# A change to a kernel

A Trainium2 kernel in raw Bass. Each change is traced through the code before it is run; then its result is given, and at the end why.

## The inputs

From the reference program:

~~~python
kernel_name = 'mk_decoder_preln_d1_seqx_r8_652bb2'
~~~

The reference program's inputs, by name, type and shape:

~~~text
x: float32 [16, 128, 128]
ctx_1024: float32 [16, 128, 128]
L0_attn_W_in: float32 [812, 128]
L0_attn_dt_bias: float32 [4]
L0_attn_B_norm_w: float32 [128]
L0_attn_C_norm_w: float32 [128]
L0_attn_B_bias: float32 [4, 128]
L0_attn_C_bias: float32 [4, 128]
L0_attn_D_param: float32 [4]
L0_attn_out_norm_w: float32 [256]
L0_attn_W_out: float32 [128, 256]
L0_xattn_W_Q: float32 [16, 128, 8]
L0_xattn_W_K: float32 [16, 128, 8]
L0_xattn_W_V: float32 [16, 128, 8]
L0_xattn_g_w: float32 [128, 128]
L0_xattn_g_b: float32 [128]
L0_xattn_out_w: float32 [128, 128]
L0_xattn_out_b: float32 [128]
L0_ffn_w1: float32 [512, 128]
L0_ffn_conv_w: float32 [512, 1, 3]
L0_ffn_conv_b: float32 [512]
L0_ffn_w2: float32 [128, 512]
~~~

## The kernel

This version passes the check below. Parts that the changes do not touch are left out, as marked.

~~~python
from contextlib import ExitStack
import numpy as np
import concourse.bass as bass
from concourse import mybir
F32 = mybir.dt.float32
BF16 = mybir.dt.bfloat16
ALU = mybir.AluOpType
ACT = mybir.ActivationFunctionType
AX = mybir.AxisListType
B, S, D = 16, 128, 128
QUAD = 4
NQ = B // QUAD
H = 4
HD = 64
DI = H * HD
# ... lines 16 to 26 left out
def bass_decoder_block(nc, a, out):
    with ExitStack() as ctx:
# ... lines 29 to 34 left out
        zv = sb("zv", [128, B, 2 * DI])
        bcs = sb("bcs", [128, B, 2 * D + SM])
        w_big = sb("w_big", [128, 2 * DI])
# ... lines 38 to 79 left out
        junk2 = sb("junk2", [128, QUAD, DI])
# ... lines 81 to 102 left out
        vc = sb("vc", [128, B, DI])
# ... lines 104 to 131 left out
        dv = y = zv[:, :, DI:2 * DI]
# ... lines 133 to 140 left out
        half = QUAD * DI
        bflat = bcs[...].rearrange("p n c -> p (n c)")
        th = bflat[:, 0:half].rearrange("p (b i) -> p b i", b=QUAD)
        sz = zv[:, :, 0:DI]
        yg = bflat[:, half:half + 2 * DI].rearrange("p (b i) -> p b i", b=2)
        ygT = bflat[:, half + 2 * DI:2 * half].rearrange("p (b i s) -> p b i s", b=2, i=2)
# ... lines 147 to 158 left out
        xdT = zv[...].rearrange("p n i -> p (n i)")[:, 0:B * S].rearrange("p (n s) -> p n s", n=B)
# ... lines 160 to 165 left out
        names = """
            ang_psum bb_ready bc_sq bc_std bcn_ready bcs_psum bcs_ready bias_psum big_psum
            blocks_zero c_ready cen_ready const_psum const_ready cos_ready csq_ready cumT_psum
            cumT_ready cum_psum cumb_ready dcoef_ready dec_ready decay_psum dot_ready dots_ready
# ... lines 170 to 177 left out
            sz_ready th_ready tp_tanh vbd_ready vc_ready w0_loaded w1_loaded w2_loaded w_abs w_sum
# ... lines 179 to 195 left out
        def held(eng, semaphore, value, first):
            if not first:
                eng.wait_ge(semaphore, value)
# ... lines 199 to 241 left out
        def _(gp):
# ... lines 243 to 276 left out
            def scale_values(g, first):
                for b in range(QUAD):
                    n = QUAD * g + b
                    if b == 0 and first:
                        gp.wait_ge(s["c_ready"], 1)
                        gp.wait_ge(s["dcoef_ready"], 1)
                        gp.wait_ge(s["zv_ready"], B)
                    v4 = zv[:, n, DI:2 * DI].rearrange("p (h u) -> p h u", h=H)
# ... lines 285 to 341 left out
                    gp.wait_ge(s["rn_ready"], n + 1)
                    held(gp, s["rgT_psum"], n - 3, first)
                    gp.tensor_tensor(rg[:, b, :], rn[:, b % 2, :], gate[:, n, :], ALU.mult).then_inc(s["rg_ready"], 1)
                    held(gp, s["x2_ready"], n - 3, first)
                    gp.tensor_tensor(xb[:, b, :], x[:, n, :], o_b[:, :], ALU.add).then_inc(s["xb_ready"], 1)
            quads(gp, gated)
        @block.scalar
        def _(act):
            act.wait_ge(s["ln_mv"], 1)
            act.wait_ge(s["eps_ready"], 1)
            act.activation(std[:, 0, :], mv[:, 0, :, 1], ACT.Sqrt, bias=eps[:, 0:1]).then_inc(s["ln_std"], 1)
            act.wait_ge(s["extra_psum"], 1)
            act.activation(w_bcs[:, C1:CG], bank[6][:, 0:2 * H], ACT.Copy).then_inc(s["extra_ready"], 1)
            act.wait_ge(s["const_psum"], 1)
            act.activation(hbc[:, :], bank[7][:, 0:H], ACT.Copy).then_inc(s["const_ready"], 1)
            def xnT_copy(n, b, first):
                act.wait_ge(s["xnT_psum"], n + 1)
                held(act, s["bcs_psum"], n - 3, first)
                held(act, s["xnT_kept"], n - 3, first)
                act.activation(xnT[:, b, :], bank[b % 2][:, 0:S], ACT.Copy).then_inc(s["xnT_ready"], 1)
            def bc_squares(n, b, first):
                act.wait_ge(s["bcs_ready"], n + 1)
                held(act, s["bc_sq"], 2 * n - 6, first)
                act.activation(junk[:, b, 0, :], bcs[:, n, CB:CB + D], ACT.Square,
                               accum_out=ssq[:, n, 0:1]).then_inc(s["bc_sq"], 1)
                act.activation(junk[:, b, 1, :], bcs[:, n, CC:CC + D], ACT.Square,
                               accum_out=ssq[:, n, 1:2]).then_inc(s["bc_sq"], 1)
            def project_start():
                for b in range(QUAD):
                    xnT_copy(b, b, True)
            def project(g, first, last):
                for b in range(QUAD):
                    n = QUAD * g + b
                    if not last:
                        xnT_copy(n + QUAD, b, False)
                    bc_squares(n, b, first)
            skewed(act, project_start, project)
            act.wait_ge(s["bc_sq"], 2 * B)
            act.activation(bcstd[:, :, :], ssq[:, :, :], ACT.Sqrt, bias=eps[:, 0:1], scale=1.0 / D).then_inc(s["bc_std"], 1)
            act.wait_ge(s["sp_u"], 1)
            act.activation(sp[1][...], sp[0][...], ACT.Abs).then_inc(s["sp_abs"], 1)
            act.wait_ge(s["sp_abs"], 1)
            act.activation(sp[2][...], sp[1][...], ACT.Exp, scale=-1.0).then_inc(s["sp_exp"], 1)
            act.activation(tp[...], bcs[:, :, CT:CT + H], ACT.Tanh, scale=0.5).then_inc(s["tp_tanh"], 1)
            def gate_and_values(g, first):
                for b in range(QUAD):
                    n = QUAD * g + b
                    act.wait_ge(s["big_psum"], n + 1)
                    act.activation(zv[:, n, :], bank[4 + b % 2][:, :], ACT.Copy).then_inc(s["zv_ready"], 1)
            quads(act, gate_and_values)
            act.wait_ge(s["pr_ready"], 1)
            act.activation(ph[5][...], ph[4][...], ACT.Abs).then_inc(s["pr_abs"], 1)
            act.activation(feat[:, :, ROT:2 * ROT], ph[4][...], ACT.Sin).then_inc(s["sin_ready"], 1)
            act.wait_ge(s["pr_abs"], 1)
            act.activation(feat[:, :, 0:ROT], ph[5][...], ACT.Sin, bias=eps[:, 1:2], scale=-1.0).then_inc(s["cos_ready"], 1)
            for i in range(2):
                act.wait_ge(s["cumT_psum"], i + 1)
                act.activation(cumT[:, 8 * i:8 * i + 8, :].rearrange("p n s -> p (n s)"),
                               bank[2 + i][0:12, :].bitcast(BF16), ACT.Copy).then_inc(s["cumT_ready"], 1)
            for i in range(NQ):
                act.wait_ge(s["featT_psum"], i + 1)
                act.activation(featT[:, QUAD * i:QUAD * i + QUAD, :].rearrange("p n s -> p (n s)"),
                               bank[4 + i][0:NF, :], ACT.Copy).then_inc(s["featT_ready"], 1)
            def turned(g, first):
                for b in range(QUAD):
                    n = QUAD * g + b
                    act.wait_ge(s["rotT_psum"], n + 1)
                    act.activation(rotT[:, :, n, :], bank[b % 2][:, 0:2 * S].rearrange("p (k s) -> p k s", k=2),
                                   ACT.Copy).then_inc(s["rotT_ready"], 1)
            quads(act, turned)
            def turned_values(n, b):
                act.wait_ge(s["ygT_psum"], n + 1)
                due(act, s["o_psum"], n - 1)
                act.activation(ygT[:, b % 2].rearrange("p i s -> p (i s)"), bank[0][:, 0:2 * S], ACT.Copy)\
                    .then_inc(s["ygT_ready"], 1)
            def out_kept(n):
                act.wait_ge(s["o_psum"], n + 1)
                act.activation(osum[:, n, :], bank[1][:, 0:D], ACT.Copy).then_inc(s["o_kept"], 1)
            def y_norm(g):
                act.wait_ge(s["y_sq"], QUAD * g + QUAD)
                act.activation(ystd[:, bass.ds(QUAD * g, QUAD)], ssy[:, bass.ds(QUAD * g, QUAD)], ACT.Sqrt,
                               bias=eps[:, 0:1], scale=1.0 / DI).then_inc(s["y_std"], 1)
# ... lines 424 to 429 stand in the diff
                        act.wait_ge(s["decay_psum"], n + 1)
                        held(act, s["wgt_ready"], n - 1, first and i < 2)
                        act.activation(dec[:, i % 2].rearrange("p h t -> p (h t)"), bank[4 + i % 2][:, :],
                                       ACT.Exp).then_inc(s["dec_ready"], 1)
                    if i >= 1:
                        act.wait_ge(s["y_ready"], 2 * n)
                        held(act, s["y_sq"], n - 4, first)
                        act.activation(junk2[:, i - 1, :], y[:, n - 1, :], ACT.Square, accum_out=ssy[:, bass.ds(n - 1, 1)])\
                            .then_inc(s["y_sq"], 1)
                    if i < QUAD:
                        if begun(n - 2):
# ... lines 441 to 448 stand in the diff
                    turned_values(n - 2, n)
                out_kept(n - 3)
            y_norm(NQ - 1)
            act.wait_ge(s["ln_mv"], 2)
            act.activation(std[:, 1, :], mv[:, 1, :, 1], ACT.Sqrt, bias=eps[:, 0:1]).then_inc(s["ln_std"], 1)
            def xn2T_copy(n, b, first):
                act.wait_ge(s["xn2T_psum"], n + 1)
                held(act, s["qg_psum"], n - 3, first)
                act.activation(xnT[:, b, :], bank[0][:, 0:S], ACT.Copy).then_inc(s["xn2T_ready"], 1)
            def gate_values(n, b, first):
                act.wait_ge(s["qk_t"], 2 * n + 2)
                held(act, s["state_psum"], n - 3, first)
                held(act, s["vbd_ready"], 4 * (n - 3), first)
                held(act, s["gb_ready"], n - 3, first)
                act.activation(gv[:, b], bass.AP(bank[2 + b % 2], D, [[512, 128], [2 * D, 2], [1, D]]),
                               ACT.Copy).then_inc(s["gv_ready"], 1)
            def retention_start():
                for i in range(QUAD + 1):
                    if i < QUAD:
                        xn2T_copy(i, i, True)
                    if i >= 1:
                        gate_values(i - 1, i - 1, True)
            def block_operands(n, b, first):
                act.wait_ge(s["qk_ready"], n + 1)
                if first and b == 0:
                    act.wait_ge(s["blocks_zero"], 4)
                held(act, s["state_psum"], n - 1, first and b < 2)
                k_tok, v_tok = (t.rearrange("p (g u) -> p g u", g=4) for t in (qk[:, b, 1, :], gv[:, b, 1, :]))
                for c in range(1, 4):
                    act.activation(kcm[0:32 * c, b % 2, :, c, :], k_tok[0:32 * c], ACT.Copy).then_inc(s["kcm_ready"], 1)
                act.wait_ge(s["qkt_ready"], n + 1)
                held(act, s["sim_psum"], n - 1, first and b < 2)
                k_chan = qkt[:, b % 2, 1, :].rearrange("p (g u) -> p g u", g=4)
                for c in range(4):
                    r = slice(32 * c, 32 * c + 32)
                    act.activation(kbd[r, b % 2, :, c, :], k_chan[r], ACT.Copy).then_inc(s["kbd_ready"], 1)
                held(act, s["out_psum"], n - 1, first and b < 2)
                for c in range(4):
                    r = slice(32 * c, 32 * c + 32)
                    act.activation(vbd[r, b % 2, :, c, :], v_tok[r], ACT.Copy).then_inc(s["vbd_ready"], 1)
            def gate_tanh(n, b, first):
                act.wait_ge(s["gb_ready"], n + 1)
                held(act, s["gate_ready"], n - 3, first)
                act.activation(gth[:, b, :], gb[:, b, :], ACT.Tanh, scale=0.5).then_inc(s["gth_ready"], 1)
            def states(n, b):
                act.wait_ge(s["state_psum"], n + 1)
                for c in range(4):
                    act.activation(mbd[32 * c:32 * c + 32, b % 2, :, c, :],
                                   bass.AP(bank[5], 32 * c * 512, [[512, 32], [128 + 32, 4], [1, 32]]),
                                   ACT.Copy).then_inc(s["mbd_ready"], 1)
            def retention(g, first, last):
                for i in range(QUAD + 1):
                    n = QUAD * g + i
                    if i >= 1:
                        states(n - 1, i - 1)
                    if i < QUAD:
                        if not last:
                            xn2T_copy(n + QUAD, i, False)
                        block_operands(n, i, first)
                        gate_tanh(n, i, first)
                    if i >= 1 and not last:
                        gate_values(n + QUAD - 1, i - 1, False)
            skewed(act, retention_start, retention)
            act.wait_ge(s["gvar_ready"], B)
            act.activation(gstd[...], gvar[...], ACT.Sqrt, bias=eps[:, 0:1], scale=1.0 / XE).then_inc(s["gstd_ready"], 1)
            def retention_out(g, first):
                for b in range(QUAD):
                    n = QUAD * g + b
                    act.wait_ge(s["rgT_psum"], n + 1)
                    held(act, s["xo_psum"], n - 3, first)
                    act.activation(rgT[:, b, :], bank[b % 2][:, 0:S], ACT.Copy).then_inc(s["rgT_ready"], 1)
            quads(act, retention_out)
            act.wait_ge(s["ln_mv"], 3)
            act.activation(std[:, 2, :], mv[:, 2, :, 1], ACT.Sqrt, bias=eps[:, 0:1]).then_inc(s["ln_std"], 1)
            def rounded_in(g, first):
                for b in range(QUAD):
                    act.wait_ge(s["qs_ready"], g + 1)
                    held(act, s["xd_ready"], QUAD * g + b - 3, first)
                    act.activation(xr[:, b, :], x3[:, b, :], ACT.Identity, scale=qs[:, b:b + 1],
                                   bias=eps[:, 2:3]).then_inc(s["xr_ready"], 1)
# ... lines 529 to 537 left out
            def conv_middle(g, c, first):
# ... lines 539 to 541 left out
                act.activation(hcv[:, c].rearrange("p b s -> p (b s)"), bank[2 + c % 2][:, :], ACT.Identity,
                               scale=cw[:, c, 1:2], bias=cw[:, c, 3:4]).then_inc(s["hc_ready"], 1)
            def silu_tanh(g, c, first):
# ... lines 545 to 547 left out
                act.activation(hth[:, c], hcv[:, c], ACT.Tanh, scale=0.5).then_inc(s["hth_ready"], 1)
            def rounded_hidden(n, b, first):
                act.wait_ge(s["h_scale"], n + 1)
                held(act, s["hqT_psum"], n - 1, first and b < 2)
                act.activation(hro[:, b % 2, :], bank[4 + b][:, :], ACT.Identity, scale=hr2[:, b:b + 1],
# ... lines 553 to 576 left out
        def _(ve):
# ... lines 578 to 670 left out
            link(ve.tensor_tensor(hb_row[...], hb_row[...], f1, ALU.mult))
            link(ve.tensor_tensor(hbs_row[...], hbs_row[...], f2, ALU.mult))
            ve.tensor_tensor(mb[...], hb_row[...], hbs_row[...], ALU.add).then_inc(s["mb_ready"], 1)
            for i in range(2):
                ve.tensor_scalar(w_out[:, i, :], w_out[:, i, :], onw[:, i:i + 1], 0.5, ALU.mult, ALU.mult)\
                    .then_inc(s["wout_ready"], 1)
            ve.wait_ge(s["w2_loaded"], W2)
            ve.tensor_reduce(wab[:, 0:1], w1[...], AX.X, ALU.add, apply_absolute_value=True).then_inc(s["w_abs"], 1)
            ve.tensor_reduce(wab[:, 1:2], w2[...].rearrange("p c d -> p (c d)"), AX.X, ALU.add, apply_absolute_value=True)\
                .then_inc(s["w_abs"], 1)
            ve.wait_ge(s["cum_psum"], 1)
            link(ve.tensor_copy(cum[...], bank[0][:, 0:B * H].rearrange("p (n h) -> p n h", h=H)))
            link(ve.tensor_copy(cumb[:, :, 0, :], cum[...]))
            link(ve.tensor_tensor(cumr[:, 0], cum[...], cumb[:, :, 0, :], ALU.subtract))
            link(ve.tensor_copy(cumb[:, :, 1, :], cumr[:, 0]))
            link(ve.tensor_tensor(cumr[:, 1], cumr[:, 0], cumb[:, :, 1, :], ALU.subtract))
            ve.tensor_copy(cumb[:, :, 2, :], cumr[:, 1]).then_inc(s["cumb_ready"], 1)
            ve.wait_ge(s["shift_psum"], 1)
            link(ve.tensor_copy(sg[5][...], bank[7][:, 0:B * H].rearrange("p (n h) -> p n h", h=H)))
            ve.tensor_tensor(cval[...], sg[3][...], sg[5][...], ALU.add).then_inc(s["c_ready"], 1)
            ve.wait_ge(s["bc_std"], 1)
            link(ve.reciprocal(bcr[...], bcstd[...]))
            def norm_bc(g, first):
                for b in range(QUAD):
                    n = QUAD * g + b
                    held(ve, s["rotT_psum"], n - 3, first)
                    for k in range(2):
                        ve.scalar_tensor_tensor(out=bcn[:, b, k, :], in0=bcs[:, n, k * D:k * D + D],
                                                scalar=bcr[:, n, k:k + 1], in1=nw_row[:, k, :],
                                                op0=ALU.mult, op1=ALU.mult).then_inc(s["bcn_ready"], 1)
                    ve.wait_ge(s["bcn_ready"], 2 * n + 2)
                    if b == 0:
                        held(ve, s["dots_ready"], g, first)
                    ve.tensor_tensor_reduce(pjunk[:, b, :], bcn[:, b, 0, :], bcn[:, b, 1, :], 1.0, 0.0, ALU.mult, ALU.add,
                                            dotq[:, b:b + 1]).then_inc(s["dot_ready"], 1)
                    if first and b == 0:
                        ve.wait_ge(s["sin_ready"], 1)
                    held(ve, s["rot_ready"], 2 * (n - 1), first and b < 2)
                    ve.tensor_tensor(rt2[:, b % 2].rearrange("p k (f r) -> p k f r", f=2),
                                     bcn[:, b, :, 0:2 * ROT].rearrange("p k (f r) -> p k f r", f=2)[:, :, ::-1, :],
                                     feat[:, n, ROT:2 * ROT].unsqueeze(1).unsqueeze(1).broadcast_to([128, 2, 2, ROT]),
                                     ALU.mult).then_inc(s["rot_sin"], 1)
                ve.wait_ge(s["dot_ready"], QUAD * g + QUAD)
                ve.tensor_copy(dot[:, bass.ds(QUAD * g, QUAD)], dotq[...]).then_inc(s["dots_ready"], 1)
            quads(ve, norm_bc)
            ve.wait_ge(s["const_ready"], 1)
            ve.wait_ge(s["dots_ready"], NQ)
            link(ve.tensor_tensor(sg[6][...], bcs[:, :, C1:C1 + H], bcr[:, :, 1:2].broadcast_to([128, B, H]), ALU.mult))
            link(ve.tensor_tensor(sg[7][...], bcs[:, :, C2:C2 + H], bcr[:, :, 0:1].broadcast_to([128, B, H]), ALU.mult))
            link(ve.tensor_tensor(sg[8][...], sg[6][...], sg[7][...], ALU.add))
            link(ve.tensor_tensor(sg[9][...], sg[8][...], dot[:, :].unsqueeze(2).broadcast_to([128, B, H]), ALU.add))
            link(ve.tensor_tensor(sg[10][...], sg[9][...], hbc[:, :].unsqueeze(1).broadcast_to([128, B, H]), ALU.add))
            link(ve.tensor_tensor(sg[11][...], sg[10][...], sg[5][...], ALU.mult))
            ve.tensor_tensor(dcoef[...], dpar[:, :].unsqueeze(1).broadcast_to([128, B, H]), sg[11][...],
                             ALU.subtract).then_inc(s["dcoef_ready"], 1)
            def y_factor(g):
                ve.wait_ge(s["y_std"], g + 1)
                linked(ve.reciprocal(yr[:, bass.ds(QUAD * g, QUAD)], ystd[:, bass.ds(QUAD * g, QUAD)]), s["yr_ready"], g + 1)
            def first_sum(n):
                ve.wait_ge(s["o_kept"], n + 1)
                linked(ve.scalar_tensor_tensor(out=x[:, n, :], in0=osum[:, n, :], scalar=yr[:, bass.ds(n, 1)], in1=x[:, n, :],
                                               op0=ALU.mult, op1=ALU.add), s["x1_ready"], n + 1)
                stats(1, n)
            def core(g, first):
                if first:
                    ve.wait_ge(s["w_sum"], 1)
                    link(ve.tensor_scalar(wme[...], bank[7][:, 0:2], 1.0 / (DH * D), 1e-5, ALU.mult, ALU.max))
                    link(ve.reciprocal(wrc[...], wme[...]))
                    link(ve.tensor_scalar(wsc[...], wme[:, 1:2], 0.5, None, ALU.mult))
                    link(ve.tensor_scalar(w1[...], w1[...], wrc[:, 0:1], MAGIC, ALU.mult, ALU.add))
                    link(ve.tensor_scalar(w1[...], w1[...], MAGIC, 1.0, ALU.subtract, ALU.min))
                    ve.tensor_scalar(w1[...], w1[...], -1.0, wme[:, 0:1], ALU.max, ALU.mult).then_inc(s["w_tern"], 1)
                    link(ve.tensor_scalar(w2[...], w2[...], wrc[:, 1:2], MAGIC, ALU.mult, ALU.add))
                    link(ve.tensor_scalar(w2[...], w2[...], MAGIC, 1.0, ALU.subtract, ALU.min))
                    ve.tensor_scalar(w2b[...], w2[...], -1.0, None, ALU.max).then_inc(s["w_tern"], 1)
                for i in range(2 * H):
                    m = 2 * H * g + i
                    ve.wait_ge(s["bias_psum"], m + 1)
                    if i == 0:
                        ve.wait_ge(s["rotT_ready"], QUAD * g + QUAD)
# ... lines 751 to 756 stand in the diff
                    if i < QUAD:
                        b, n = i, QUAD * g + i
                        ve.wait_ge(s["gram_psum"], n + 1)
                        ve.wait_ge(s["dec_ready"], n + 1)
                        held(ve, s["y_psum"], n - 1, first and b < 2)
                        ve.tensor_tensor(wgt[:, b % 2].rearrange("p h t -> p (h t)"), bank[2 + b % 2][:, :],
                                         dec[:, b % 2].rearrange("p h t -> p (h t)"), ALU.mult).then_inc(s["wgt_ready"], 1)
                    if i >= 1:
                        b, n = i - 1, QUAD * g + i - 1
                        ve.wait_ge(s["y_psum"], n + 1)
                        ve.wait_ge(s["vc_ready"], 2 * n + 2)
                        for c in range(2):
                            ve.tensor_tensor(y[:, n, :].rearrange("p (e u) -> p e u", e=2)[:, :, c * HD:c * HD + HD],
                                             bass.AP(bank[6 + b % 2], c * (128 + HD), [[512, 128], [256, 2], [1, HD]]),
                                             dv[:, n, :].rearrange("p (e u) -> p e u", e=2)[:, :, c * HD:c * HD + HD],
                                             ALU.add).then_inc(s["y_ready"], 1)
                        ve.wait_ge(s["y_ready"], 2 * n + 2)
# ... lines 774 to 786 stand in the diff
                first_sum(n)
            mean_var(1)
            ve.wait_ge(s["w2_loaded"], W2)
            ve.tensor_scalar(w_xo[...], w_xo[...], 0.5, None, ALU.mult).then_inc(s["wxo_ready"], 1)
            recip_std(1)
            def xn2(n, b, first):
                held(ve, s["xn2T_psum"], n - 3, first)
                normed(xn[:, b, :], 1, n).then_inc(s["xn2_ready"], 1)
            def xpos(n, b, first):
                ve.wait_ge(s["kv_psum"], n + 1)
                held(ve, s["qk_ready"], n - 3, first)
                q_k = bass.AP(bank[2 + b % 2], 0, [[512, 128], [2 * D, 2], [1, D]])
                ve.tensor_tensor(qk1[:, b], q_k, xc[...], ALU.mult).then_inc(s["qk_t"], 1)
                ve.tensor_tensor(qk2[:, b].rearrange("p k (e r) -> p k e r", r=2), pair_swapped(bank[2 + b % 2], 0, 2 * D),
                                 xs[...].rearrange("p k (e r) -> p k e r", r=2), ALU.mult).then_inc(s["qk_t"], 1)
            def retention_start():
                for b in range(QUAD):
                    xn2(b, b, True)
                for b in range(QUAD):
                    xpos(b, b, True)
            head_of = hm[:, :].unsqueeze(1).unsqueeze(3).broadcast_to([128, 4, 4, 32])
            def to_channels(n, b, first):
                ve.wait_ge(s["qk_ready"], n + 1)
                held(ve, s["qexp_ready"], n - 1, first and b < 2)
                held(ve, s["kbd_ready"], 4 * (n - 1), first and b < 2)
                ve.transpose(qkt[:, b % 2].rearrange("p k d -> p (k d)"), qk[:, b].rearrange("p k d -> p (k d)"))\
                    .then_inc(s["qkt_ready"], 1)
            def scores(n, b, first):
                ve.wait_ge(s["sim_psum"], n + 1)
                held(ve, s["out_psum"], n - 1, first and b < 2)
                ve.tensor_tensor(sim[:, b % 2].rearrange("p g c u -> p (g c) u"),
                                 bank[(1, 4)[b % 2]][:, :].rearrange("p (g u) -> p g u", u=32),
                                 cmask[:, :].unsqueeze(1).broadcast_to([128, 16, 32]), ALU.mult).then_inc(s["sim_ready"], 1)
            def collect(n, b, first):
                ve.wait_ge(s["out_psum"], n + 1)
                linked(ve.tensor_tensor(ex[:, b % 2], bank[6 + b % 2][:, :].rearrange("p (g c u) -> p g c u", g=4, c=4),
                                        head_of, ALU.mult), s["ex_ready"], n + 1)
                linked(ve.tensor_reduce(hsum[:, b % 2], ex[:, b % 2].rearrange("p g c u -> p g u c"), AX.X, ALU.add),
                       s["hsum_ready"], n + 1)
                held(ve, s["cen_ready"], n - 3, first)
                linked(ve.transpose(ret[:, b, :], hsum[:, b % 2].rearrange("p g u -> p (g u)")), s["ret_ready"], n + 1)
                r3 = ret[:, b, :].rearrange("p (h e) -> p h e", h=XH)
                linked(ve.tensor_reduce(rsum[:, b, :], r3, AX.X, ALU.add), s["rsum_ready"], n + 1)
                ve.scalar_tensor_tensor(out=cen[:, n, :].rearrange("p (h e) -> p h e", h=XH),
                                        in0=rsum[:, b, :].unsqueeze(2).broadcast_to([128, XH, XE]), scalar=-1.0 / XE,
                                        in1=r3, op0=ALU.mult, op1=ALU.add).then_inc(s["cen_ready"], 1)
            def doubled_gate(n, b):
                ve.wait_ge(s["gth_ready"], n + 1)
                ve.scalar_tensor_tensor(out=gate[:, n, :], in0=gth[:, b, :], scalar=1.0, in1=gb[:, b, :],
                                        op0=ALU.add, op1=ALU.mult).then_inc(s["gate_ready"], 1)
            def variance(n, b):
                ve.wait_ge(s["csq_ready"], n + 1)
                ve.tensor_reduce(gvar[:, n, :], csq[:, b, :].rearrange("p (h e) -> p h e", h=XH), AX.X, ALU.add)\
                    .then_inc(s["gvar_ready"], 1)
            def retention(g, first, last):
                for i in range(QUAD + 3):
                    n = QUAD * g + i
                    if i < QUAD:
                        to_channels(n, i, first)
                    if 1 <= i <= QUAD:
                        scores(n - 1, i - 1, first)
                    if i < QUAD and not last:
                        xn2(n + QUAD, i, False)
                    if 1 <= i <= QUAD:
                        doubled_gate(n - 1, i - 1)
                    if 2 <= i < QUAD + 2:
                        collect(n - 2, i - 2, first)
                    if 1 <= i <= QUAD and not last:
                        xpos(n + QUAD - 1, i - 1, False)
                    if i >= 3:
                        variance(n - 3, i - 3)
            skewed(ve, retention_start, retention)
            ve.wait_ge(s["gstd_ready"], 1)
            ve.reciprocal(grs[...], gstd[...]).then_inc(s["grs_ready"], 1)
            def retention_out(g, first):
                for b in range(QUAD):
                    n = QUAD * g + b
                    ve.wait_ge(s["xo_psum"], n + 1)
                    ve.wait_ge(s["xb_ready"], n + 1)
                    linked(ve.tensor_tensor(x[:, n, :], bank[2 + b % 2][:, 0:D], xb[:, b, :], ALU.add), s["x2_ready"], n + 1)
# ... lines 867 to 1203 left out
def constants():
# ... lines 1205 to 1219 left out
    scale = base[None, :] ** ((np.arange(S) - S // 2) / 512.0)[:, None]
# ... lines 1221 to 1224 left out
    for k in range(2):
        sc, dc = (scale, decay) if k == 0 else (1 / scale, 1 / decay)
# ... lines 1227 to 1234 left out
def kernel(**inputs):
# ... lines 1236 to 1244 left out
    w_b, w_c = w_in[2 * DI:2 * DI + D][order], w_in[2 * DI + D:2 * DI + 2 * D][order]
    w_s = w_in[2 * DI + 2 * D:2 * DI + 2 * D + 3 * H]
    w_a = w_in[2 * DI + 2 * D + 3 * H:]
# ... lines 1248 to 1251 left out
    arrays = {
        "x": i["x"], "ctxT": i["ctx_1024"].transpose(2, 0, 1),
        "w_big": w_in[0:2 * DI].T, "w_bc": _np.concatenate([w_b, w_c, w_s]).T, "w_ang": w_a.T,
# ... lines 1255 to 1278 left out
~~~

## The check

Each version is built for the chip and then run in the instruction-level simulator with its race detector on. The run must end, and the outputs must be finite and agree with the reference within bounds. A version can fail by a data race, a semaphore race, a deadlock, NaN or inf, wrong values, a read of memory that it has not written, or a refusal by the build. The simulator fills memory that was never written with NaN and refuses most reads of bytes that still belong to an earlier tile.

## Change 1, to the kernel above

~~~diff
--- before.py
+++ after.py
@@ -424,6 +424,10 @@
             def decays(g, first):
                 if not first:
                     y_norm(g - 1)
+                for b in range(QUAD):
+                    n = QUAD * g + b
+                    held(act, s["sz_ready"], n - 3, first)
+                    act.activation(th[:, b, :], zv[:, n, 0:DI], ACT.Tanh, scale=0.5).then_inc(s["th_ready"], 1)
                 for i in range(QUAD + 1):
                     n = QUAD * g + i
                     if i < QUAD:
@@ -441,8 +445,6 @@
                             turned_values(n - 2, i)
                         if begun(n - 3):
                             out_kept(n - 3)
-                        held(act, s["sz_ready"], n - 3, first)
-                        act.activation(th[:, i, :], zv[:, n, 0:DI], ACT.Tanh, scale=0.5).then_inc(s["th_ready"], 1)
             quads(act, decays)
             for n in range(B, B + 3):
                 if n < B + 2:
@@ -751,6 +753,11 @@
                         held(ve, s["gram_psum"], QUAD * g, first)
                     ve.tensor_tensor(kq[:, i, :, :], bank[i % 4][:, :].rearrange("p (b s) -> p b s", b=QUAD),
                                      rotT[:, i // H, bass.ds(QUAD * g, QUAD), :], ALU.add).then_inc(s["kq_ready"], 1)
+                    if i % 2 == 1:
+                        b, n = i // 2, QUAD * g + i // 2
+                        ve.wait_ge(s["th_ready"], n + 1)
+                        ve.scalar_tensor_tensor(out=sz[:, n, :], in0=th[:, b, :], scalar=1.0, in1=zv[:, n, 0:DI],
+                                                op0=ALU.add, op1=ALU.mult).then_inc(s["sz_ready"], 1)
                 if not first:
                     y_factor(g - 1)
                 for i in range(QUAD + 1):
@@ -774,13 +781,8 @@
                         ve.wait_ge(s["sz_ready"], n + 1)
                         held(ve, s["ygT_psum"], n - 1, first and b < 2)
                         ve.tensor_tensor(yg[:, b % 2, :], y[:, n, :], sz[:, n, :], ALU.mult).then_inc(s["yg_ready"], 1)
-                    if i < QUAD:
-                        b, n = i, QUAD * g + i
-                        ve.wait_ge(s["th_ready"], n + 1)
-                        ve.scalar_tensor_tensor(out=sz[:, n, :], in0=th[:, b, :], scalar=1.0, in1=zv[:, n, 0:DI],
-                                                op0=ALU.add, op1=ALU.mult).then_inc(s["sz_ready"], 1)
-                        if not first:
-                            first_sum(n - QUAD)
+                    if i < QUAD and not first:
+                        first_sum(QUAD * g + i - QUAD)
             quads(ve, core)
             y_factor(NQ - 1)
             for n in range(B - QUAD, B):
~~~

### Trace

1. The diff, hunk by hunk.
 - ACT, start of `decays`: four `Tanh` writes to `th[:, 0..3, :]` per quad, reading `zv[:, n, 0:DI]`, waiting `sz_ready` and incrementing `th_ready`. They now precede every `decay_psum` wait of that quad.
 - ACT, inner loop: the same `Tanh` and its `held` are removed from behind the `Exp` into `dec`.
 - VectorE, kq loop: at i = 1, 3, 5, 7 there is a wait on `th_ready` and a write of `sz[:, n, :]` with `sz_ready` incremented.
 - VectorE, second loop: the old `sz` block is removed. `first_sum(QUAD * g + i - QUAD)` stays.

2. Indices and counts. For g=0 ACT writes n=0..3 and skips the holds, so `th_ready` reaches 4. VectorE at i=1,3,5,7 has n=0,1,2,3 and waits for 1,2,3,4. For g=1, n=4..7, ACT holds `sz_ready` at 1,2,3,4. These are met by quad 0's four writes, so each `th` slot has been read before it is rewritten. For g=3, n=12..15, the holds are 9..12, and `sz_ready` is 12 after quad 2. The counts close, with one producer per semaphore.

3. Operands. `sz = zv[:, :, 0:DI]` is an in-place write of the bytes that `Tanh` read, and `th_ready` n+1 orders the two. `th`, `zv` and `sz` are SBUF tensors at partition 0, so two SBUF inputs in one VectorE op start in the same quadrant. The later `ve.wait_ge(s["sz_ready"], n + 1)` before `yg` still covers the read of `sz`. No space is added.

4. Could the new waits cycle? For quad 0, ACT's `Tanh` writes need only ACT's earlier queue, so the VectorE wait at i=1 is met. For quad 1, ACT first finishes `decays(0)`. Its waits there are on `decay_psum`, `wgt_ready`, `y_ready` up to 8, and `turned_values`/`out_kept` items. VectorE supplies its share in `core(0)`, before the kq loop of quad 1. `y_norm(0)` waits `y_sq` 4, which ACT itself increments. PE's order of the bias and ygT work is left out, so a cycle through PE for g>=1 cannot be settled. The printed lines show none.

5. What memory is `th`? `bflat = bcs[...].rearrange("p n c -> p (n c)")` and `th = bflat[:, 0:half]`, with half = 4*256 = 1024 elements. A `bcs` row is 2*128 + SM = 256 + SM elements. `th[:, 0]` is flat 0..255 and `th[:, 1]` is flat 256..511. `bc_squares` reads `CB:CB + D` and `CC:CC + D`, the two 128-wide parts. The small columns `CT`, `C1` and `C2` lie in the SM part, so for n=0 they begin at or after flat 256 if the two wide parts come first (the constants are left out). Whatever the exact layout, 1024 elements span whole rows of `bcs` for any modest SM, small columns included. So `th` overwrites B/C data and the small columns of the first batches. Every reader of these must be finished first.

6. The readers of `bcs` on printed lines:
 - `bc_squares` and the `tp` Tanh are on ACT, far earlier, and ACT itself waits for `bc_sq` at `2 * B` behind the squares.
 - `norm_bc` on VectorE reads `bcs[:, n, k * D:k * D + D]`.
 - After `norm_bc`, VectorE runs `link(ve.tensor_tensor(sg[6][...], bcs[:, :, C1:C1 + H], ...))` and `link(ve.tensor_tensor(sg[7][...], bcs[:, :, C2:C2 + H], ...))`. Both cover all 16 batches.

7. Is `norm_bc` finished before ACT's first new `Tanh`? Before `decays`, ACT runs `turned`, whose last wait is `rotT_psum` 16. The transposed rotation for n=15 needs `bcn` of n=15 and `rot_sin` for n=15, both from `norm_bc`. VectorE's strict queue and its `bcn_ready` waits put the earlier `bcs` reads before that. The wide reads close on `act.wait_ge(s["rotT_psum"], n + 1)`.

8. Are the `sg[6]` and `sg[7]` reads finished before it? After `rot_sin` for n=15, VectorE still has the wait `dot_ready` 16, the `dot` copy, the wait `const_ready`, the wait `dots_ready` 4, then `sg[6]` and `sg[7]`. `rotT_psum` 16 needs only the rotation operands, which exist before those instructions. ACT's other earlier waits (`cumT_psum`, `featT_psum`, `pr_ready`, `big_psum`) serve data made without `sg[6]`; `featT_psum` in particular must precede the rotation. No printed ACT wait names `dcoef_ready`, and the `link` increments are awaited on VectorE. With `first` true, the `sz_ready` hold emits nothing either.

9. Could a hidden GpSimd or PE wait put `dcoef_ready` in front of `rotT_psum` 16? `dcoef` needs `dots_ready` NQ, hence all of `norm_bc`, which is held on `rotT_psum` up to 12. Only the last four rotation transposes could wait for it without a deadlock. The printed GpSimd wait on `dcoef_ready` is in `scale_values`, guarded by `b == 0 and first`. It serves `dv`, not the rotation. A full `quads` pass of rotations cannot sit behind it. The PE lines are left out, but a rotation transpose has no use for `dcoef`.

10. What ordered it before? The old `Tanh` for n=0 stood behind `act.wait_ge(s["decay_psum"], n + 1)`. The kq loop takes eight bias results over four banks (`bank[i % 4]`), so reusing a bank needs `kq_ready`. VectorE produces `kq_ready` only after `sg[6]`, `sg[7]` and `dcoef`. The gram and decay work of the quad follows the kq results, so `decay_psum` 1 plausibly carried the order; the PE lines that would show it are left out. The new code puts `th` ahead of that wait. Even `th[:, 1]`, `th[:, 2]` and `th[:, 3]` are written without it.

11. Does VectorE's new `th_ready` wait help? It orders ACT's write before VectorE's later read of `th`. The missing edge runs the other way, from VectorE's `bcs` read to ACT's write. The Trainium skill's architecture page says engines run in parallel and synchronize only through semaphores, so queue positions on two engines give nothing.

12. Weighing. The counts, operands and in-place `sz` all close. The fault met first is in quad 0: ACT's `Tanh` into `th` (bytes of `bcs`) against VectorE's `sg[6]`/`sg[7]` reads of the C1/C2 columns in the same rows. No printed semaphore orders them. In practice VectorE may well read first, so values could survive, but the race detector should report the pair. A cycle through the unseen PE order is a weaker, later possibility. The forecast is a data race.

Verdict before the run: it fails with a data race (chance of passing: 10 in 100).

### Result

The version failed with a data race.

~~~text
RaceCondition: Single-core race (core 0)
WRITE(bcs) without proper synchronization with prior op READ(bcs) which is DVE instruction #191, but this WRITE is only synchronized with DVE instructions through #189.
Prior Instruction I-2686 : DVE TensorTensor wait:S[dots_ready]>=4 out=[dt.float32@sg6_set:[[64, 128], [1, 64]]] in=[dt.float32@bcs_set+268:[[4928, 128], [308, 16], [1, 4]], dt.float32@bcr_set+1:[[32, 128], [2, 16], [0, 4]]] op=AluOpType.mult  update:S[small]++1
Current Instruction I-1246 : ACT Activation out=[dt.float32@bcs_set+256:[[4928, 128], [1, 256]]] in=[dt.float32@zv_set+512:[[8192, 128], [1, 256]], 0, 0.5, 0] func=ActivationFunctionType.Tanh  update:S[th_ready]++1
~~~

## Trying a fix

Steps 8 and 12 found this. The message's ACT write at `bcs`+256 (256 elements, `zv`+512) is `th[:, 1, :]`. I-2686 is the `sg[6]` read from `bcs`+268, DVE #191; ACT is ordered only through #189. ACT must wait for `dcoef_ready`, which follows both reads.

~~~diff
--- before.py
+++ after.py
@@ -423,5 +423,7 @@
                                bias=eps[:, 0:1], scale=1.0 / DI).then_inc(s["y_std"], 1)
             def decays(g, first):
-                if not first:
+                if first:
+                    act.wait_ge(s["dcoef_ready"], 1)
+                else:
                     y_norm(g - 1)
                 for b in range(QUAD):
~~~

`dcoef_ready` rises once, after the linked `sg[6]` and `sg[7]` reads, so 1 orders both before every `th` write. Its producer precedes `core` and needs nothing from `decays`, so the wait adds no cycle. `quads` passes the first quad separately, and later quads inherit the order. Risks left are a hidden reader of `bcs` on GpSimd, and a left-out PE order that closes a cycle through `ygT_psum` or `o_psum` and the new `th_ready` waits. Chance of passing: 84 in 100.

The patched version passed the check.

The run confirms that the `dcoef_ready` wait closes the race, and no second fault or cycle showed; the patched version was not run on a chip. The early `Tanh` block and the new `sz` placement stay. The wait sits slightly later than the fault needs: it also covers `sg[8]` to `sg[11]` and the write of `dcoef`, so quad 0's `Tanh` gives up any overlap with those VectorE instructions.

## Why change 1 failed

The deciding rule is in the code: `th` is a view of `bcs` (`bflat[:, 0:half]`), so a semaphore must order ACT's writes after the last VectorE reads of the bytes they cover. In the passing kernel each `Tanh` stood behind the `decay_psum` wait. The order likely reached VectorE through `kq_ready`, but the PE lines are left out.

A chip has the same unordered pair. The Trainium skill's architecture page says engines synchronize only through semaphores and that unsynced access is a real hazard. A late read would take tanh values as `C1`. How often that would happen is not run.

The trace in hindsight. Step 8 decided it: `rotT_psum` 16 needs nothing after `rot_sin` for n=15, so `sg[6]` and `sg[7]` stay unordered against ACT. Step 5 left SM open; the message's row of 308 gives SM = 52, and 1024 elements span three whole rows and 100 elements of a fourth.

Steps 4, 8, 9 and 10 rested partly on left-out PE lines. The result settles the doubt of step 9: no hidden edge covered `sg[6]`. The possible cycle of step 4 did not show in the patched version, which keeps the early `Tanh` block and the new `sz` placement and ran to its end. Step 12's remark that VectorE may read first holds in the simulated run, where the READ is the prior operation; for a chip it is a guess, not run.

To carry over. When a write to a buffer that aliases another tensor is moved ahead of a cross-engine wait, list the last reads and writes that other engines make of every aliased column, small ones included, and check that some wait still ahead of the write on the writing engine, directly or through a chain of semaphores, covers each.
